# A change to a kernel

A Trainium2 kernel in Tile for eight cores. Each change is traced through the code before it is run; then its result is given, and at the end why.

## The inputs

From the reference program:

~~~python
kernel_name = 'mk_xattn_ffn_d2_seqx_r8_54e696'
~~~

The reference program's inputs, by name, type and shape, before any split over the cores:

~~~text
x: bfloat16 [32, 128, 128]
ctx_1024: bfloat16 [32, 128, 128]
L0_xattn_w_q: bfloat16 [128, 128]
L0_xattn_b_q: bfloat16 [128]
L0_xattn_w_k: bfloat16 [128, 128]
L0_xattn_b_k: bfloat16 [128]
L0_xattn_w_v: bfloat16 [128, 128]
L0_xattn_b_v: bfloat16 [128]
L0_xattn_w_o: bfloat16 [128, 128]
L0_xattn_b_o: bfloat16 [128]
L0_ffn_gate_w: bfloat16 [8, 128]
L0_ffn_expert_w: bfloat16 [8, 128, 128]
L1_xattn_Wq: bfloat16 [128, 128]
L1_xattn_bq: bfloat16 [128]
L1_xattn_Wk: bfloat16 [128, 128]
L1_xattn_bk: bfloat16 [128]
L1_xattn_Wv: bfloat16 [128, 128]
L1_xattn_bv: bfloat16 [128]
L1_xattn_Wo: bfloat16 [128, 128]
L1_xattn_bo: bfloat16 [128]
L1_ffn_router_w: bfloat16 [128, 8]
L1_ffn_gate_proj: bfloat16 [8, 128, 352]
L1_ffn_up_proj: bfloat16 [8, 128, 352]
L1_ffn_down_proj: bfloat16 [8, 352, 128]
~~~

## The kernel

This version passes the check below.

~~~python
import heapq
import numpy as np
import concourse.bass as bass
import concourse.tile as tile
from concourse import mybir
from concourse.replica_groups import PhysicalAddress, get_dma_mask_from_physical, logical_to_physical_core_id
BF = mybir.dt.bfloat16
FH = mybir.dt.float16
F32 = mybir.dt.float32
U32 = mybir.dt.uint32
ACTF = mybir.ActivationFunctionType
ALU = mybir.AluOpType
PSUM = bass.MemoryType.PSUM
NB = 4
P = 128
H = 16
DH = 8
E = 8
F = 352
SCALE = float(1.0 / np.sqrt(8.0))
def input_shard_spec():
    ax = ("core_a", "core_b", "hbm")
    return {"x": (ax, None, None), "ctx_1024": (ax, None, None)}
def kernel(tc, ins, outs):
    nc = tc.nc
    out = outs[0]
    x_d, ctx_d = ins["x"], ins["ctx_1024"]
    hm = ((np.arange(P)[:, None] // DH) % 4 == np.arange(4)[None, :]).astype(np.float32)
    cst_d = nc.inline_tensor(np.concatenate([hm, np.tile(np.arange(8, dtype=np.float32), (P, 1))], axis=1), "c_f32")
    with (
        tc.tile_pool(name="const", bufs=1) as cp,
        tc.tile_pool(name="work", bufs=4) as wp,
        tc.tile_pool(name="ps", bufs=8, space=PSUM) as ps,
    ):
        def gen(shape, dt=F32):
            return ps.tile(shape, dt, name="g", tag="g")
        def wk(shape, dt, name, bufs=None):
            if bufs is None:
                return wp.tile(shape, dt, name=name, tag=name)
            return wp.tile(shape, dt, name=name, tag=name, bufs=bufs)
        cx = cp.tile([P, NB, P], BF, name="cx")
        nc.scalar.dma_start(out=cx[:], in_=ctx_d.rearrange("b t d -> t b d"))
        xb = cp.tile([P, NB, P], BF, name="xb")
        nc.sync.dma_start(out=xb[:], in_=x_d.rearrange("b t d -> t b d"))
        w0 = cp.tile([P, 4, P], BF, name="w0")
        names0 = ["L0_xattn_w_q", "L0_xattn_w_k", "L0_xattn_w_v", "L0_xattn_w_o"]
        nc.scalar.dma_start(out=w0[:, 1, :], in_=ins[names0[1]][:, :])
        cst = cp.tile([P, 12], F32, name="cst")
        nc.sync.dma_start(out=cst[:], in_=cst_d[:])
        hmask = cst[:, 0:4]
        iota8 = cst[:, 4:12]
        nc.sync.dma_start(out=w0[:, 0, :], in_=ins[names0[0]][:, :])
        nc.sync.dma_start(out=w0[:, 2, :], in_=ins[names0[2]][:, :])
        nc.sync.dma_start(out=w0[:, 3, :], in_=ins[names0[3]][:, :])
        bo = cp.tile([P, 2, P], BF, name="bo")
        nc.sync.dma_start(out=bo[:, 0, :], in_=ins["L0_xattn_b_o"][:].partition_broadcast(P))
        gw = cp.tile([E, P], BF, name="gw")
        nc.sync.dma_start(out=gw[:], in_=ins["L0_ffn_gate_w"][:, :])
        ew = cp.tile([P, E, P], BF, name="ew")
        nc.sync.dma_start(out=ew[:], in_=ins["L0_ffn_expert_w"].rearrange("e f h -> f e h"))
        w1 = cp.tile([P, 4, P], BF, name="w1")
        for i, n in enumerate(["L1_xattn_Wq", "L1_xattn_Wk", "L1_xattn_Wv", "L1_xattn_Wo"]):
            nc.sync.dma_start(out=w1[:, i, :], in_=ins[n][:, :])
        nc.sync.dma_start(out=bo[:, 1, :], in_=ins["L1_xattn_bo"][:].partition_broadcast(P))
        rw = cp.tile([P, E], BF, name="rw")
        nc.sync.dma_start(out=rw[:], in_=ins["L1_ffn_router_w"][:, :])
        wg = cp.tile([P, E * F + 32], BF, name="wg")
        wu = cp.tile([P, E * F + 32], BF, name="wu")
        nc.sync.dma_start(out=wg[:, :E * F].rearrange("d (e f) -> d e f", e=E),
                          in_=ins["L1_ffn_gate_proj"].rearrange("e d f -> d e f"))
        nc.sync.dma_start(out=wu[:, :E * F].rearrange("d (e f) -> d e f", e=E),
                          in_=ins["L1_ffn_up_proj"].rearrange("e d f -> d e f"))
        wd = cp.tile([P, E, 3, P], BF, name="wd")
        dn = ins["L1_ffn_down_proj"]
        nc.sync.dma_start(out=wd[:, :, 0, :], in_=dn[:, 0:128, :].rearrange("e f d -> f e d"))
        nc.sync.dma_start(out=wd[:, :, 1, :], in_=dn[:, 128:256, :].rearrange("e f d -> f e d"))
        nc.sync.dma_start(out=wd[:96, :, 2, :], in_=dn[:, 256:352, :].rearrange("e f d -> f e d"))
        if True:
            zero = cp.tile([P, 512], BF, name="zero")
            idb = cp.tile([P, P], BF, name="idb")
            idh = cp.tile([P, P], FH, name="idh")
            mhalf = cp.tile([P, NB], F32, name="mhalf")
            pb = cp.tile([P, 4], BF, name="pb")
            pbf = cp.tile([P, 4], F32, name="pbf")
            nc.vector.memset(zero[:], 0.0)
            nc.vector.memset(idb[:], 1.0)
            nc.vector.memset(mhalf[:], -0.5)
            nc.gpsimd.affine_select(out=idb[:], in_=idb[:], pattern=[[-1, P]], compare_op=ALU.is_equal, fill=0.0,
                                    base=0, channel_multiplier=1)
            for i, n in enumerate(["L0_xattn_b_q", "L0_xattn_b_v", "L1_xattn_bq", "L1_xattn_bv"]):
                nc.gpsimd.dma_start(out=pb[:, i:i + 1], in_=ins[n][:].unsqueeze(1))
            nc.vector.tensor_copy(idh[:], idb[:])
            warm = gen([P, 512])
            for _ in range(7):
                nc.tensor.matmul(warm[:], lhsT=zero[:, 0:P], rhs=zero[:], start=True, stop=True)
            cxT = cp.tile([P, NB, P], BF, name="cxT")
            w0T = cp.tile([P, 4, P], BF, name="w0T")
            W = [[w0T[:, i, :] for i in range(4)], [w1[:, i, :] for i in range(4)]]
            xn0 = cp.tile([P, NB, P], FH, name="xn0")
            xnT = cp.tile([P, NB, P], FH, name="xnT")
            mv0 = cp.tile([P, NB, 2], F32, name="mv0")
            rs0 = cp.tile([P, NB], F32, name="rs0")
            KT, V = [None] * 2, [None] * 2
            KT[0] = cp.tile([P, 4, NB * P], FH, name="ktm0")
            KT[1] = cp.tile([P, 4, NB * P], FH, name="ktm1")
            V[0] = cp.tile([P, NB, H, DH + 1], FH, name="v0")
            V[1] = cp.tile([P, NB, H, DH + 1], FH, name="v1")
            def stats0(b):
                st = wk([P, 6], F32, "st")
                nc.vector.bn_stats(out=st[:], in_=xb[:, b, :])
                nc.vector.bn_aggr(out=mv0[:, b, :], in_=st[:])
            def rstd0(b0, b1):
                nc.vector.tensor_scalar(rs0[:, b0:b1], mv0[:, b0:b1, 1], 1e-5, None, ALU.add)
                nc.gpsimd.tensor_tensor(rs0[:, b0:b1], rs0[:, b0:b1], mhalf[:, b0:b1], ALU.pow)
            def norm0(b):
                nc.vector.tensor_scalar(xn0[:, b, :], xb[:, b, :], mv0[:, b, 0:1], rs0[:, b:b + 1], ALU.subtract, ALU.mult)
            def transposed(src_aps, ident, dt):
                tp = gen([P, len(src_aps), P], dt)
                for i, s in enumerate(src_aps):
                    nc.tensor.transpose(tp[:, i, :], s, ident)
                return tp
            stats0(0)
            rstd0(0, 1)
            t_cx = transposed([cx[:, b, :] for b in range(NB)], idb[:], BF)
            nc.scalar.copy(cxT[:], t_cx[:])
            t_wk = transposed([w0[:, 1, :]], idb[:], BF)
            nc.vector.tensor_copy(w0T[:, 1:2, :], t_wk[:])
            t_wq = transposed([w0[:, 0, :]], idb[:], BF)
            nc.vector.tensor_copy(w0T[:, 0:1, :], t_wq[:])
            g_k = gen([P, NB * P])
            nc.tensor.matmul(g_k[:], lhsT=W[0][1], rhs=cxT[:].rearrange("p b t -> p (b t)"), start=True, stop=True)
            norm0(0)
            t_x0 = transposed([xn0[:, 0, :]], idh[:], FH)
            def keys0(lo, hi):
                for j in range(2):
                    nc.scalar.mul(KT[0][:, j, lo:hi], g_k[:, lo:hi], hmask[:, j:j + 1])
                for j in range(2, 4):
                    nc.vector.tensor_scalar(KT[0][:, j, lo:hi], g_k[:, lo:hi], hmask[:, j:j + 1], None, ALU.mult)
            keys0(0, P)
            nc.vector.tensor_copy(xnT[:, 0:1, :], t_x0[:])
            nc.gpsimd.tensor_copy(pbf[:, 0:2], pb[:, 0:2])
            for b in range(1, NB):
                stats0(b)
            rstd0(1, 4)
            t_wv = transposed([w0[:, 2, :]], idb[:], BF)
            nc.scalar.copy(w0T[:, 2:3, :], t_wv[:])
            t_wo = transposed([w0[:, 3, :]], idb[:], BF)
            keys0(P, NB * P)
            rall = cp.tile([P, 2, NB, H], F32, name="rall")
            ones = cp.tile([P, 1], F32, name="ones")
            nc.vector.memset(ones[:], 1.0)
            state = {"exp": 0, "router": 0}
            def need(*keys):
                while not all(state.get(k) for k in keys):
                    yield None, 0.05
            def setup1():
                nc.gpsimd.memset(V[0][:, :, :, DH:DH + 1], 1.0)
                g = gen([P, NB, H, DH])
                for b in range(NB):
                    nc.tensor.matmul(g[:, b, :, :].rearrange("p h d -> p (h d)"), lhsT=cxT[:, b, :], rhs=W[0][2],
                                     start=True, stop=True)
                yield "P", 0.4
                nc.vector.tensor_copy(V[0][:, :, :, 0:DH], g[:])
                state["v0"] = 1
                yield "V", 0.6
                for b in range(1, NB):
                    norm0(b)
                    yield "V", 0.22, "run"
                t_x = transposed([xn0[:, b, :] for b in range(1, NB)], idh[:], FH)
                yield "P", 0.2
                nc.vector.tensor_copy(xnT[:, 1:NB, :], t_x[:])
                state["xnT"] = 1
                yield "V", 0.3
                nc.scalar.copy(w0T[:, 3:4, :], t_wo[:])
                state["wo"] = 1
                yield "A", 0.2
            ewT = cp.tile([P, E, P], BF, name="ewT")
            gwT = cp.tile([P, E], BF, name="gwT")
            cmask = cp.tile([P, P], BF, name="cmask")
            def setup2():
                yield None, 2.0
                tp = gen([P, E], BF)
                nc.tensor.transpose(tp[:], gw[:], idb[:E, :E])
                nc.vector.tensor_copy(gwT[:], tp[:])
                state["gw"] = 1
                nc.gpsimd.memset(cmask[:], 0.0)
                nc.gpsimd.affine_select(out=cmask[:], in_=cmask[:], pattern=[[1, P]], compare_op=ALU.is_ge, fill=-1e30,
                                        base=0, channel_multiplier=-1)
                nc.gpsimd.tensor_copy(pbf[:, 2:4], pb[:, 2:4])
                nc.gpsimd.memset(every[:], 0.0)
                state["cc"] = comm.__enter__()
                nc.gpsimd.memset(wg[:, E * F:], 0.0)
                nc.gpsimd.memset(wu[:, E * F:], 0.0)
                yield "G", 4.0, "bg"
                for k in range(2):
                    tp = gen([P, 4, P], BF)
                    for i in range(4):
                        nc.tensor.transpose(tp[:, i, :], ew[:, 4 * k + i, :], idb[:])
                    yield "P", 0.45
                    nc.vector.tensor_copy(ewT[:, 4 * k:4 * k + 4, :], tp[:])
                    state["ew%d" % k] = 1
                    yield "V", 0.33
                kt = cp.tile([P, NB * P], FH, name="kt1")
                g = gen([P, NB * P])
                nc.tensor.matmul(g[:], lhsT=W[1][1], rhs=cxT[:].rearrange("p b t -> p (b t)"), start=True, stop=True)
                yield "P", 0.43
                nc.scalar.copy(kt[:], g[:])
                yield "A", 0.48
                for j in range(4):
                    nc.vector.tensor_scalar(KT[1][:, j, :], kt[:], hmask[:, j:j + 1], None, ALU.mult)
                    yield "V", 0.26
                nc.gpsimd.memset(V[1][:, :, :, DH:DH + 1], 1.0)
                g = gen([P, NB, H, DH])
                for b in range(NB):
                    nc.tensor.matmul(g[:, b, :, :].rearrange("p h d -> p (h d)"), lhsT=cxT[:, b, :], rhs=W[1][2],
                                     start=True, stop=True)
                yield "P", 0.43
                nc.scalar.copy(V[1][:, :, :, 0:DH], g[:])
                state["kv1"] = 1
                yield "A", 0.48
            def layernorm(src, dst):
                st = wk([P, 6], F32, "st")
                nc.vector.bn_stats(out=st[:], in_=src)
                mv = wk([P, 2], F32, "mv")
                yield "V", 0.2
                nc.vector.bn_aggr(out=mv[:], in_=st[:])
                yield "V", 0.08
                rs = wk([P, 1], F32, "rs")
                nc.gpsimd.tensor_scalar(rs[:], mv[:, 1:2], 1e-5, None, ALU.add)
                nc.gpsimd.tensor_tensor(rs[:], rs[:], mhalf[:, 0:1], ALU.pow)
                yield "G", 0.78
                nc.vector.tensor_scalar(dst, src, mv[:, 0:1], rs[:], ALU.subtract, ALU.mult)
                yield "V", 0.3
            def attention(l, b, xT, exact):
                q = gen([P, P])
                nc.tensor.matmul(q[:], lhsT=W[l][0], rhs=xT, start=True, stop=True)
                yield "P", 0.06
                qT = wk([P, P], FH, "qT")
                if l == 0:
                    nc.vector.tensor_scalar(qT[:], q[:], pbf[:, 2 * l:2 * l + 1], None, ALU.add)
                    yield "V", 0.26
                else:
                    nc.scalar.activation(qT[:], q[:], ACTF.Identity, bias=pbf[:, 2 * l:2 * l + 1])
                    yield "A", 0.25
                pr = wk([P, H, P], BF, "pr")
                if exact:
                    px = wk([P, H, P], FH, "px", 1)
                    sx = wk([P, 4, P], F32, "sx", 1)
                    mx = wk([P, H], F32, "mx", 1)
                    for g4 in range(4):
                        r = slice(32 * g4, 32 * g4 + 32)
                        s = gen([P, 4, P])
                        if l == 1:
                            nc.tensor.matmul(s[:], lhsT=cmask[:], rhs=idb[:].unsqueeze(1).broadcast_to([P, 4, P]),
                                             start=True, stop=False, skip_group_check=True)
                        nc.tensor.matmul(s[:], lhsT=qT[r, :], rhs=KT[l][r, :, b * P:(b + 1) * P],
                                         start=(l == 0), stop=True, skip_group_check=True)
                        m4 = mx[:, 4 * g4:4 * g4 + 4]
                        nc.vector.tensor_reduce(out=m4, in_=s[:], axis=mybir.AxisListType.X, op=ALU.max)
                        nc.vector.tensor_tensor(sx[:], s[:], m4.unsqueeze(2).broadcast_to([P, 4, P]), ALU.subtract)
                        nc.scalar.activation(px[:, 4 * g4:4 * g4 + 4, :], sx[:], ACTF.Exp, scale=SCALE)
                        tp = gen([P, 4, P], FH)
                        for j in range(4):
                            nc.tensor.transpose(tp[:, j, :], px[:, 4 * g4 + j, :], idh[:])
                        nc.vector.tensor_copy(pr[:, 4 * g4:4 * g4 + 4, :], tp[:])
                else:
                    ss = []
                    for g4 in range(4):
                        s = gen([P, 4, P])
                        if l == 1 and g4 >= 2:
                            nc.tensor.matmul(s[:], lhsT=idb[:], rhs=cmask[:].unsqueeze(1).broadcast_to([P, 4, P]),
                                             start=True, stop=False, skip_group_check=True)
                        ss.append(s)
                    for j in range(4):
                        for g4 in range(4):
                            r = slice(32 * g4, 32 * g4 + 32)
                            nc.tensor.matmul(ss[g4][:, j, :], lhsT=KT[l][r, j, b * P:(b + 1) * P], rhs=qT[r, :],
                                             start=(l == 0 or g4 < 2), stop=True, skip_group_check=True)
                    yield "P", 0.35 + 0.5 * l
                    for g4 in range(4):
                        ph = pr[:, 4 * g4:4 * g4 + 4, :]
                        nc.scalar.activation(ph, ss[g4][:], ACTF.Exp, scale=0.5 * SCALE)
                        yield ("A", 0.48, "run") if g4 < 3 else ("A", 0.48)
                        if l == 1 and g4 < 2:
                            nc.gpsimd.affine_select(out=ph, in_=ph, pattern=[[0, 4], [1, P]], compare_op=ALU.is_ge, fill=0.0,
                                                    base=0, channel_multiplier=-1)
                            yield "G", 0.58, "bg"
                yield from need("kv1" if l else "v0")
                o = gen([P, H, DH + 1])
                for h in range(H):
                    nc.tensor.matmul(o[:, h, :], lhsT=pr[:, h, :], rhs=V[l][:, b, h, :], start=True, stop=True)
                yield "P", 0.45
                rc = rall[:, l, b, :]
                nc.vector.reciprocal(rc, o[:, :, DH])
                on = wk([P, H, DH], FH, "on")
                if l == 1:
                    state["att"] += 1
                nc.vector.tensor_tensor(on[:], o[:, :, 0:DH], rc.unsqueeze(2).broadcast_to([P, H, DH]), ALU.mult)
                yield "V", 0.5
                tp = gen([P, P], FH)
                nc.tensor.transpose(tp[:], on[:].rearrange("p h d -> p (h d)"), idh[:])
                y = gen([P, P])
                nc.tensor.matmul(y[:], lhsT=idb[:], rhs=bo[:, l, :], start=True, stop=False)
                if l == 0:
                    nc.tensor.matmul(y[:], lhsT=idb[:], rhs=xb[:, b, :], start=False, stop=False)
                yield "P", 0.18
                oT = wk([P, P], FH, "oT")
                if l == 0:
                    nc.vector.tensor_scalar(oT[:], tp[:], pbf[:, 2 * l + 1:2 * l + 2], None, ALU.add)
                    yield "V", 0.2
                else:
                    nc.scalar.activation(oT[:], tp[:], ACTF.Identity, bias=pbf[:, 2 * l + 1:2 * l + 2])
                    yield "A", 0.25
                yield from need("wo")
                nc.tensor.matmul(y[:], lhsT=oT[:], rhs=W[l][3], start=False, stop=True)
                yield "P", 0.06
                return y
            def transpose1(src, dst):
                tp = gen([P, P], FH)
                nc.tensor.transpose(tp[:], src, idh[:])
                yield "P", 0.06
                nc.scalar.copy(dst, tp[:])
                yield "A", 0.16
            def diagonals(w8):
                dg = wk([P, E, P], FH, "dg")
                for k in range(2):
                    nc.gpsimd.affine_select(out=dg[:, 4 * k:4 * k + 4, :], in_=w8[:, 4 * k:4 * k + 4].unsqueeze(2).broadcast_to([P, 4, P]),
                                            pattern=[[0, 4], [-1, P]], compare_op=ALU.is_equal, fill=0.0, base=0, channel_multiplier=1)
                    yield ("G", 0.58, "run") if k == 0 else ("G", 0.58)
                return dg
            x3 = cp.tile([P, NB, P], F32, name="x3")
            flag = cp.tile([1, 1], mybir.dt.int32, name="flag")
            state["att"] = 0
            x3nT = cp.tile([P, NB, P], FH, name="x3nT")
            xw = [cp.tile([P, E, 2, P], FH, name="xw%d" % i) for i in range(2)]
            fin = cp.tile([P, NB, P], BF, name="fin")
            def batch(b, exact=False):
                if b:
                    yield from need("xnT")
                y = yield from attention(0, b, xnT[:, b, :], exact)
                x1 = wk([P, P], F32, "x1")
                nc.scalar.copy(x1[:], y[:])
                yield "A", 0.16, "bg"
                xn = wk([P, P], FH, "xn")
                yield from layernorm(y[:], xn[:])
                xT = wk([P, P], FH, "xT")
                yield from transpose1(xn[:], xT[:])
                yield from need("gw", "ew0", "ew1")
                gs = gen([P, E])
                nc.tensor.matmul(gs[:], lhsT=xT[:], rhs=gwT[:], start=True, stop=True)
                yield "P", 0.05
                m8 = wk([P, 8], F32, "m8")
                nc.vector.max(out=m8[:], in_=gs[:])
                yield "V", 0.08
                i8 = wk([P, 8], U32, "i8")
                nc.vector.max_index(out=i8[:], in_max=m8[:], in_values=gs[:])
                ys = wk([P, E, P], FH, "xe")
                yv = []
                for k in range(2):
                    g = gen([P, 4, P])
                    nc.tensor.matmul(g[:].rearrange("p e t -> p (e t)"), lhsT=xT[:],
                                     rhs=ewT[:, 4 * k:4 * k + 4, :].rearrange("p e t -> p (e t)"), start=True, stop=True)
                    yv.append(g)
                yield "P", 0.43, "bg"
                yield "V", 0.08
                oh = wk([P, E], FH, "oh")
                nc.vector.tensor_tensor(oh[:], iota8, i8[:, 0:1].broadcast_to([P, E]), ALU.is_equal)
                yield "V", 0.08
                nc.scalar.copy(ys[:, 0:4, :], yv[0][:])
                yield "A", 0.48, "bg"
                nc.vector.tensor_copy(ys[:, 4:8, :], yv[1][:])
                yield "V", 0.6, "bg"
                dg = yield from diagonals(oh[:])
                y = gen([P, P])
                nc.tensor.matmul(y[:], lhsT=idh[:], rhs=xn[:], start=True, stop=False)
                for e in range(E):
                    nc.tensor.matmul(y[:], lhsT=dg[:, e, :], rhs=ys[:, e, :], start=False, stop=(e == E - 1))
                yield "P", 0.5
                x2 = wk([P, P], F32, "x2")
                nc.vector.tensor_tensor(x2[:], y[:], x1[:], ALU.add)
                yield "V", 0.2
                xn = wk([P, P], FH, "xn")
                yield from layernorm(x2[:], xn[:])
                xT = wk([P, P], FH, "xT")
                yield from transpose1(xn[:], xT[:])
                yield from need("kv1")
                y = yield from attention(1, b, xT[:], exact)
                nc.vector.tensor_tensor(x3[:, b, :], y[:], x2[:], ALU.add)
                yield "V", 0.2
                state["exp"] += 1
                xn = wk([P, P], FH, "xn")
                yield from layernorm(x3[:, b, :], xn[:])
                yield from transpose1(xn[:], x3nT[:, b, :])
                rs = gen([P, E])
                nc.tensor.matmul(rs[:], lhsT=x3nT[:, b, :], rhs=rw[:], start=True, stop=True)
                yield "P", 0.05
                m8 = wk([P, 8], F32, "m8")
                nc.vector.max(out=m8[:], in_=rs[:])
                yield "V", 0.08
                i8 = wk([P, 8], U32, "i8")
                nc.vector.max_index(out=i8[:], in_max=m8[:], in_values=rs[:])
                df = wk([P, 2], F32, "df")
                nc.vector.tensor_tensor(df[:, 0:1], m8[:, 0:1], m8[:, 1:2], ALU.subtract)
                yield "V", 0.2
                nc.scalar.activation(df[:, 1:2], df[:, 0:1], ACTF.Tanh, scale=0.5)
                yield "A", 0.1, "bg"
                oh2 = wk([P, 2, E], F32, "oh2")
                nc.vector.tensor_tensor(oh2[:], iota8.unsqueeze(1).broadcast_to([P, 2, E]),
                                        i8[:, 0:2].unsqueeze(2).broadcast_to([P, 2, E]), ALU.is_equal)
                hd = wk([P, 2, E], F32, "hd")
                nc.gpsimd.tensor_tensor(hd[:, 0, :], oh2[:, 0, :], oh2[:, 1, :], ALU.subtract)
                nc.gpsimd.tensor_tensor(hd[:, 1, :], oh2[:, 0, :], oh2[:, 1, :], ALU.add)
                yield "V", 0.1
                yield "G", 0.35
                w8f = wk([P, E], F32, "w8f")
                nc.vector.scalar_tensor_tensor(w8f[:], hd[:, 0, :], df[:, 1:2], hd[:, 1, :], ALU.mult, ALU.add)
                w8 = wk([P, E], FH, "w8")
                nc.vector.tensor_scalar(w8[:], w8f[:], 0.5, None, ALU.mult)
                yield "V", 0.3
                dg = yield from diagonals(w8[:])
                for k in range(2):
                    g = gen([P, 4, P])
                    nc.tensor.matmul(g[:].rearrange("p e t -> p (e t)"), lhsT=xn[:],
                                     rhs=dg[:, 4 * k:4 * k + 4, :].rearrange("p e t -> p (e t)"), start=True, stop=True)
                    yield "P", 0.22
                    dst = xw[b // 2][:, 4 * k:4 * k + 4, b % 2, :]
                    if k == 0:
                        nc.scalar.copy(dst, g[:])
                        yield "A", 0.48, "bg"
                    else:
                        nc.vector.tensor_copy(dst, g[:])
                        yield "V", 0.6
                state["router"] += 1
            def guard():
                while state["att"] < NB:
                    yield None, 0.3
                ra = rall[:].rearrange("p l b h -> p (l b h)")
                bad = cp.tile([P, P], F32, name="bad")
                bc = cp.tile([P, 1], F32, name="bc")
                nc.vector.tensor_scalar(bad[:], ra, 1e12, None, ALU.is_lt)
                nc.vector.scalar_tensor_tensor(bad[:], ra, 1e-20, bad[:], ALU.is_gt, ALU.mult, accum_out=bc[:])
                yield "V", 0.6
                g = gen([1, 1])
                nc.tensor.matmul(g[:], lhsT=bc[:], rhs=ones[:], start=True, stop=True)
                yield "P", 0.1
                nc.vector.tensor_copy(flag[:], g[:])
                yield "V", 0.1
                state["flagged"] = 1
                state["flag"] = nc.values_load(flag[0:1, 0:1], engines=[mybir.EngineType.PE, mybir.EngineType.Activation, mybir.EngineType.DVE, mybir.EngineType.Pool], min_val=0, max_val=P * P)
            def moe(hf):
                while state["exp"] < NB or state["router"] < 2 * hf + 2 or (hf and not state.get("half")):
                    yield None, 0.3
                yield from experts(hf)
                if hf == 0:
                    yield from need("flagged")
                    with tc.If(state["flag"] < P * P + 1):
                        for b in range(NB):
                            for _ in batch(b, True):
                                pass
                        for _ in experts(0):
                            pass
                    state["half"] = 1
                send(hf)
            def experts(hf):
                xT = x3nT[:, 2 * hf:2 * hf + 2, :].rearrange("p b t -> p (b t)")
                pend = None
                y = None
                def down(u, hh):
                    for k in range(2):
                        e, i = divmod(2 * u + k, 3)
                        kk = 96 if i == 2 else 128
                        for t in range(2):
                            nc.tensor.matmul(y[:, t, :], lhsT=hh[:kk, k, 128 * t:128 * t + 128], rhs=wd[:kk, e, i, :],
                                             start=(u == 0 and k == 0 and t == 0), stop=(u == 11 and k == 1), skip_group_check=True)
                for u in range(12):
                    gp = gen([P, 2, 256])
                    for k in range(2):
                        e, i = divmod(2 * u + k, 3)
                        c = e * F + 128 * i
                        nc.tensor.matmul(gp[:, k, :], lhsT=wg[:, c:c + 128], rhs=xT, start=True, stop=True)
                    sg = wk([P, 2, 256], FH, "sg", 3)
                    nc.scalar.activation(sg[:], gp[:], ACTF.Silu)
                    up = gen([P, 2, 256])
                    for k in range(2):
                        e, i = divmod(2 * u + k, 3)
                        c = e * F + 128 * i
                        nc.tensor.matmul(up[:, k, :], lhsT=wu[:, c:c + 128],
                                         rhs=xw[hf][:, e, :, :].rearrange("p b t -> p (b t)"), start=True, stop=True)
                    yield "P", 0.55
                    hh = wk([P, 2, 256], FH, "hh", 4)
                    nc.vector.tensor_tensor(hh[:], up[:], sg[:], ALU.mult)
                    if pend is not None:
                        if y is None:
                            y = gen([P, 2, P])
                        down(*pend)
                        yield "P", 0.3
                    pend = (u, hh)
                down(*pend)
                nc.vector.tensor_tensor(fin[:, 2 * hf:2 * hf + 2, :], y[:], x3[:, 2 * hf:2 * hf + 2, :], ALU.add)
                yield "V", 0.4
            every = cp.tile([P, 2, 8, 2 * P], BF, name="every")
            def route(arm, src, dst):
                first = arm.logical - arm.logical % 8
                ps, pd = (logical_to_physical_core_id(first + r, arm.node_id_4, trn_type="TRN2") for r in (src, dst))
                return PhysicalAddress.from_phys(pd, node_id=arm.node_id_4), get_dma_mask_from_physical(ps, pd)
            def send(hf):
                for arm in tc.SwitchCoreId([mybir.EngineType.Pool]):
                    rank = arm.logical % 8
                    to, engines = route(arm, rank, 0)
                    state["cc"].remote_dma(every[:, hf, rank, :], fin[:, 2 * hf:2 * hf + 2, :].rearrange("p b d -> p (b d)"),
                                  remote_sem=state["cc"].sems[hf], pid=to.pnc, routing_id=to.rid, dma_engine_mask=engines)
                    if rank == 0:
                        n = sum(route(arm, r, 0)[1].bit_count() for r in range(8))
                        state["cc"].wait_inc(state["cc"].sems[hf], n, acquire=[every[:, hf]])
                eng = (nc.sync, nc.sync if hf == 0 else nc.scalar)
                for k in range(2):
                    eng[k].dma_start(out=out.rearrange("(r b) t d -> b t r d", r=8)[2 * hf + k],
                                     in_=every[:, hf, :, P * k:P * k + P])
            comm = tc.collective(replica_groups=[list(range(8))], shared_outs=[every[:]], sems=2)
            with tc.manual_schedule(engines={mybir.EngineType.PE, mybir.EngineType.Activation, mybir.EngineType.DVE, mybir.EngineType.Pool}):
                free = {"P": 0.0, "A": 0.0, "V": 0.0, "G": 0.0, None: 0.0}
                heap = [(0.0, 8, setup1()), (0.0, 9, setup2())] + [(2.0 * b, b, batch(b)) for b in range(NB)]
                heap += [(1.0, 9.5, guard()), (1.0, 10, moe(0)), (1.0, 11, moe(1))]
                heapq.heapify(heap)
                while heap:
                    t, k, gen_ = heapq.heappop(heap)
                    while state["exp"] < NB and free["P"] + 0.8 < t:
                        nc.tensor.matmul(warm[:], lhsT=zero[:, 0:P], rhs=zero[:], start=True, stop=True)
                        free["P"] += 0.5
                    try:
                        e, dt, *kind = next(gen_)
                    except StopIteration:
                        continue
                    done = (t if e is None else max(t, free[e])) + dt
                    free[e] = done
                    heapq.heappush(heap, (t if kind == ["bg"] else done if kind == ["run"] else done + 0.18, k, gen_))
        comm.__exit__(None, None, None)
~~~

## The check

Each version is built for the chip and then run in the instruction-level simulator with its race detector on. The run must end, and the outputs must be finite and agree with the reference within bounds. A version can fail by a data race, a semaphore race, a deadlock, NaN or inf, wrong values, a read of memory that it has not written, or a refusal by the build. The simulator fills memory that was never written with NaN and refuses most reads of bytes that still belong to an earlier tile. Tile gives a tile its slot at its first write; tiles of one tag take their slots in the order in which the code first writes them, while other ready work may be reordered; a deadlock over slots is found when the kernel is built. The race detector takes semaphore waits and drains, with what follows from them, as order. Queue order serves between TensorE's matmuls and transposes, except in the row-tile case below; on another engine it does not order a compute instruction's write after an earlier compute instruction's read, whatever the distance. It also counts as data races, when nothing orders them, two engines on one PSUM bank and 32-partition quadrant, reads included; two matmuls from different row tiles of one tiling mode into one bank and quadrant; and two Pool instructions in which different Q7 cores both read or both write the same 16 partitions, the cores being counted from each operand's start partition. A wait on an engine's compute instruction covers its earlier compute instructions. Most reads of SBUF or PSUM bytes last written under another tensor's name are refused, padding included.

## Change 1, to the kernel above

~~~diff
--- before.py
+++ after.py
@@ -1,4 +1,5 @@
 import heapq
+from types import SimpleNamespace
 import numpy as np
 import concourse.bass as bass
 import concourse.tile as tile
@@ -231,7 +232,7 @@
                 yield "G", 0.78
                 nc.vector.tensor_scalar(dst, src, mv[:, 0:1], rs[:], ALU.subtract, ALU.mult)
                 yield "V", 0.3
-            def attention(l, b, xT, exact):
+            def attention(l, B, xT, exact):
                 q = gen([P, P])
                 nc.tensor.matmul(q[:], lhsT=W[l][0], rhs=xT, start=True, stop=True)
                 yield "P", 0.06
@@ -253,7 +254,7 @@
                         if l == 1:
                             nc.tensor.matmul(s[:], lhsT=cmask[:], rhs=idb[:].unsqueeze(1).broadcast_to([P, 4, P]),
                                              start=True, stop=False, skip_group_check=True)
-                        nc.tensor.matmul(s[:], lhsT=qT[r, :], rhs=KT[l][r, :, b * P:(b + 1) * P],
+                        nc.tensor.matmul(s[:], lhsT=qT[r, :], rhs=B.K[l][r, :, :],
                                          start=(l == 0), stop=True, skip_group_check=True)
                         m4 = mx[:, 4 * g4:4 * g4 + 4]
                         nc.vector.tensor_reduce(out=m4, in_=s[:], axis=mybir.AxisListType.X, op=ALU.max)
@@ -274,7 +275,7 @@
                     for j in range(4):
                         for g4 in range(4):
                             r = slice(32 * g4, 32 * g4 + 32)
-                            nc.tensor.matmul(ss[g4][:, j, :], lhsT=KT[l][r, j, b * P:(b + 1) * P], rhs=qT[r, :],
+                            nc.tensor.matmul(ss[g4][:, j, :], lhsT=B.K[l][r, j, :], rhs=qT[r, :],
                                              start=(l == 0 or g4 < 2), stop=True, skip_group_check=True)
                     yield "P", 0.35 + 0.5 * l
                     for g4 in range(4):
@@ -288,9 +289,9 @@
                 yield from need("kv1" if l else "v0")
                 o = gen([P, H, DH + 1])
                 for h in range(H):
-                    nc.tensor.matmul(o[:, h, :], lhsT=pr[:, h, :], rhs=V[l][:, b, h, :], start=True, stop=True)
+                    nc.tensor.matmul(o[:, h, :], lhsT=pr[:, h, :], rhs=B.V[l][:, h, :], start=True, stop=True)
                 yield "P", 0.45
-                rc = rall[:, l, b, :]
+                rc = B.rc[l]
                 nc.vector.reciprocal(rc, o[:, :, DH])
                 on = wk([P, H, DH], FH, "on")
                 if l == 1:
@@ -302,7 +303,7 @@
                 y = gen([P, P])
                 nc.tensor.matmul(y[:], lhsT=idb[:], rhs=bo[:, l, :], start=True, stop=False)
                 if l == 0:
-                    nc.tensor.matmul(y[:], lhsT=idb[:], rhs=xb[:, b, :], start=False, stop=False)
+                    nc.tensor.matmul(y[:], lhsT=idb[:], rhs=B.xb, start=False, stop=False)
                 yield "P", 0.18
                 oT = wk([P, P], FH, "oT")
                 if l == 0:
@@ -332,12 +333,19 @@
             flag = cp.tile([1, 1], mybir.dt.int32, name="flag")
             state["att"] = 0
             x3nT = cp.tile([P, NB, P], FH, name="x3nT")
-            xw = [cp.tile([P, E, 2, P], FH, name="xw%d" % i) for i in range(2)]
+            xw = cp.tile([P, E, NB, P], FH, name="xw")
             fin = cp.tile([P, NB, P], BF, name="fin")
-            def batch(b, exact=False):
+            def operands(b):
+                c = slice(b * P, b * P + P)
+                return SimpleNamespace(xnT=xnT[:, b, :], xb=xb[:, b, :], K=[k[:, :, c] for k in KT], V=[v[:, b] for v in V],
+                                       rc=[rall[:, l, b, :] for l in range(2)],
+                                       x3=x3[:, b, :], x3nT=x3nT[:, b, :], xw=xw[:, :, b, :])
+            def batch(b, B=None):
+                exact = B is not None
                 if b:
                     yield from need("xnT")
-                y = yield from attention(0, b, xnT[:, b, :], exact)
+                B = B or operands(b)
+                y = yield from attention(0, B, B.xnT, exact)
                 x1 = wk([P, P], F32, "x1")
                 nc.scalar.copy(x1[:], y[:])
                 yield "A", 0.16, "bg"
@@ -384,15 +392,15 @@
                 xT = wk([P, P], FH, "xT")
                 yield from transpose1(xn[:], xT[:])
                 yield from need("kv1")
-                y = yield from attention(1, b, xT[:], exact)
-                nc.vector.tensor_tensor(x3[:, b, :], y[:], x2[:], ALU.add)
+                y = yield from attention(1, B, xT[:], exact)
+                nc.vector.tensor_tensor(B.x3, y[:], x2[:], ALU.add)
                 yield "V", 0.2
                 state["exp"] += 1
                 xn = wk([P, P], FH, "xn")
-                yield from layernorm(x3[:, b, :], xn[:])
-                yield from transpose1(xn[:], x3nT[:, b, :])
+                yield from layernorm(B.x3, xn[:])
+                yield from transpose1(xn[:], B.x3nT)
                 rs = gen([P, E])
-                nc.tensor.matmul(rs[:], lhsT=x3nT[:, b, :], rhs=rw[:], start=True, stop=True)
+                nc.tensor.matmul(rs[:], lhsT=B.x3nT, rhs=rw[:], start=True, stop=True)
                 yield "P", 0.05
                 m8 = wk([P, 8], F32, "m8")
                 nc.vector.max(out=m8[:], in_=rs[:])
@@ -423,7 +431,7 @@
                     nc.tensor.matmul(g[:].rearrange("p e t -> p (e t)"), lhsT=xn[:],
                                      rhs=dg[:, 4 * k:4 * k + 4, :].rearrange("p e t -> p (e t)"), start=True, stop=True)
                     yield "P", 0.22
-                    dst = xw[b // 2][:, 4 * k:4 * k + 4, b % 2, :]
+                    dst = B.xw[:, 4 * k:4 * k + 4, :]
                     if k == 0:
                         nc.scalar.copy(dst, g[:])
                         yield "A", 0.48, "bg"
@@ -454,13 +462,54 @@
                 if hf == 0:
                     yield from need("flagged")
                     with tc.If(state["flag"] < P * P + 1):
-                        for b in range(NB):
-                            for _ in batch(b, True):
-                                pass
-                        for _ in experts(0):
-                            pass
+                        again()
                     state["half"] = 1
                 send(hf)
+            def again():
+                sb = lambda shape, dt, name: cp.tile(shape, dt, name="again_" + name)
+                B = SimpleNamespace(xnT=sb([P, P], FH, "xnT"), xb=sb([P, P], BF, "xb"), x3=sb([P, P], F32, "x3"),
+                                    x3nT=sb([P, P], FH, "x3nT"), xw=sb([P, E, P], FH, "xw"),
+                                    K=[sb([P, 4, P], FH, "k%d" % l) for l in range(2)],
+                                    V=[sb([P, H, DH + 1], FH, "v%d" % l) for l in range(2)],
+                                    rc=[sb([P, H], F32, "rc%d" % l) for l in range(2)])
+                A = SimpleNamespace(**{k: [v[:] for v in t] if isinstance(t, list) else t[:] for k, t in vars(B).items()})
+                cpy = nc.vector.tensor_copy
+                with tc.For_i(0, NB, 1) as i:
+                    one = lambda t: t[:, bass.ds(i, 1), :].rearrange("p b d -> p (b d)")
+                    cpy(A.xnT, one(xnT))
+                    cpy(A.xb, one(xb))
+                    for l in range(2):
+                        cpy(A.K[l], KT[l][:, :, bass.ds(i * P, P)])
+                        cpy(A.V[l], V[l][:, bass.ds(i, 1), :, :].rearrange("p b h d -> p (b h) d"))
+                    for _ in batch(0, A):
+                        pass
+                    cpy(one(x3), A.x3)
+                    cpy(one(x3nT), A.x3nT)
+                    cpy(xw[:, :, bass.ds(i, 1), :].rearrange("p e b d -> p e (b d)"), A.xw)
+                acc = sb([P, 2, P], F32, "acc")
+                g1, u1 = sb([P, 384], BF, "g1"), sb([P, 384], BF, "u1")
+                d1, w1 = sb([P, 3, P], BF, "d1"), sb([P, 2 * P], FH, "w1")
+                cpy(acc[:], x3[:, 0:2, :])
+                with tc.For_i(0, E, 1) as e:
+                    cpy(g1[:], wg[:, bass.ds(e * F, 384)])
+                    cpy(u1[:], wu[:, bass.ds(e * F, 384)])
+                    cpy(d1[:], wd[:, bass.ds(e, 1), :, :].rearrange("p e i d -> p (e i) d"))
+                    cpy(w1[:], xw[:, bass.ds(e, 1), 0:2, :].rearrange("p e b d -> p (e b d)"))
+                    y = gen([P, 2, P])
+                    for i in range(3):
+                        kk = 96 if i == 2 else 128
+                        gu = gen([P, 2, 256])
+                        nc.tensor.matmul(gu[:, 0, :], lhsT=g1[:, 128 * i:128 * i + 128],
+                                         rhs=x3nT[:, 0:2, :].rearrange("p b t -> p (b t)"), start=True, stop=True)
+                        nc.tensor.matmul(gu[:, 1, :], lhsT=u1[:, 128 * i:128 * i + 128], rhs=w1[:], start=True, stop=True)
+                        sg = wk([P, 2, 256], FH, "sg", 3)
+                        nc.scalar.activation(sg[:, 0, :], gu[:, 0, :], ACTF.Silu)
+                        nc.vector.tensor_tensor(sg[:, 1, :], gu[:, 1, :], sg[:, 0, :], ALU.mult)
+                        for t in range(2):
+                            nc.tensor.matmul(y[:, t, :], lhsT=sg[:kk, 1, 128 * t:128 * t + 128], rhs=d1[:kk, i, :],
+                                             start=(i == 0 and t == 0), stop=(i == 2), skip_group_check=True)
+                    nc.vector.tensor_tensor(acc[:], y[:], acc[:], ALU.add)
+                cpy(fin[:, 0:2, :], acc[:])
             def experts(hf):
                 xT = x3nT[:, 2 * hf:2 * hf + 2, :].rearrange("p b t -> p (b t)")
                 pend = None
@@ -485,7 +534,7 @@
                         e, i = divmod(2 * u + k, 3)
                         c = e * F + 128 * i
                         nc.tensor.matmul(up[:, k, :], lhsT=wu[:, c:c + 128],
-                                         rhs=xw[hf][:, e, :, :].rearrange("p b t -> p (b t)"), start=True, stop=True)
+                                         rhs=xw[:, e, 2 * hf:2 * hf + 2, :].rearrange("p b t -> p (b t)"), start=True, stop=True)
                     yield "P", 0.55
                     hh = wk([P, 2, 256], FH, "hh", 4)
                     nc.vector.tensor_tensor(hh[:], up[:], sg[:], ALU.mult)
~~~

### Trace

1. Hunks in order.
 - An import of `SimpleNamespace` is added.
 - `attention` takes an operand bundle `B` in place of `b`. The reads of `KT`, `V`, `rall` and `xb` become `B.K`, `B.V`, `B.rc` and `B.xb`.
 - `xw` becomes one tile `[P, E, NB, P]` FH in place of two `[P, E, 2, P]` tiles. `operands(b)` slices the shared tiles.
 - `batch` takes `B`, and `exact` now means that a bundle was handed in. `x3`, `x3nT` and `xw` go through the bundle.
 - The body of `tc.If` becomes `again()`, which has two `For_i` loops, staging tiles `again_*` in `cp`, and PSUM tag `g`.
 - `experts` reads `xw[:, e, 2 * hf:2 * hf + 2, :]`.

2. Does the fast path still name the same bytes? For b=0, `k[:, :, c]` is columns 0:128 of each of the 4 planes, and `B.K[l][r, j, :]` is the former `KT[l][r, j, 0:128]`. For b=3 the slice is 384:512. `v[:, b]` then `[:, h, :]` equals `V[l][:, b, h, :]`. `rc`, `xb`, `x3` and `x3nT` match likewise. `operands` names all of these lazily, after `need`, and makes only views. Nothing changes here.

3. Is the merged `xw` correct in layout? One partition holds 8·4·128 FH = 8192 bytes, the same as the two old tiles together. In `experts(1)`, `xw[:, e, 2:4, :]` has b step 128, so `(b t)` merges to 256 contiguous elements, the same N. The write `B.xw[:, 4 * k:4 * k + 4, :]` is `[P, 4, P]` with step 512 and matches `g`. This closes on the shapes.

4. Does the `If` body run at all? `flag` is a count of good entries, at most 128·128 = 16384, and the condition is `state["flag"] < P * P + 1`, that is, below 16385. It is always true, so every instruction of `again()` executes.

5. First loop, trips i=0, 2, 3. `one(xnT)` at i=3 is columns 384:512 of 512, in range. `KT[l][:, :, bass.ds(i * P, P)]` at i=3 ends at 512. `V[l][:, ds(i,1), :, :]` has b step 144 and h step 9, so `(b h)` merges. Every source has a writer: `xnT` from `t_x0` and `t_x`, `KT[0]` from `keys0`, `KT[1]` from `setup2`, and the `V` ones columns from the two memsets. `exp` ≥ 4 before `moe(0)` goes on means that every batch has passed `kv1`. No unwritten byte is read there.

6. Inside the loop, `batch(0, A)` runs once in the trace. `B or operands(b)` keeps A, since a namespace is truthy. The `need` keys `gw`, `ew0`, `ew1`, `kv1`, `v0` and `wo` are all set, so no generator spins. `A.x3`, `A.x3nT` and `A.xw` are written in the batch before they are copied out: `A.xw` in two halves (k=0 by ScalarE, k=1 by VectorE), 8 experts in all. `router` now rises by 1 instead of 4. `moe(1)` needs 4 and the four fast batches supply that alone, so it cannot starve. If it starts one batch early, `again()` has already filled all four columns of `xw`.

7. Second loop, weights. `wg[:, bass.ds(e * F, 384)]`: e=0 reads 0:384; e=4 reads 1408:1792; e=7 reads 2464:2848. The tile has 2816+32 = 2848 columns, and the last 32 are set by `nc.gpsimd.memset(wg[:, E * F:], 0.0)`, with the same line for `wu`. In bounds and written. Chunk i=2 takes columns 256:384, of which the last 32 belong to the next expert or the pad; only `sg[:96, ...]` is used afterwards.

8. The third copy: `cpy(d1[:], wd[:, bass.ds(e, 1), :, :].rearrange("p e i d -> p (e i) d"))`. It takes 128 partitions × 3 × 128. Who writes those bytes?
 - `wd[:, :, 0, :]` and `wd[:, :, 1, :]` are loaded on all 128 partitions.
 - The third load is `nc.sync.dma_start(out=wd[:96, :, 2, :], in_=dn[:, 256:352, :]...)`, so only partitions 0–95.
 - No memset touches `wd`; the pads that the code zeroes are those of `wg` and `wu` alone.
 - So `wd[96:128, e, 2, :]` is never written for any e, and the copy reads 32 × 128 such elements already at e=0.
 - The old `down` read only `wd[:kk, e, i, :]` with kk=96 for i=2, so it never met these rows.

9. Would the unwritten rows reach the output? The down matmul uses `d1[:kk, i, :]` with kk=96 at i=2, so rows 96–127 of plane 2 stay out of `y`, `acc` and `fin`. The value would be harmless, but the read is not: the memory there is NaN fill, VectorE reads it in a plain copy and writes NaN into `d1`.

10. `w1` copy: the slice has e size 1 with step 512, and b, d with steps 128 and 1. Merging `(e b d)` needs a size-1 dim to be ignored; the printed lines do not show how the builder treats it. The local `w1` shadows the weight tile only inside `again`; `W` already holds the weight's slices.

11. PSUM in the second loop. `gu` is 2·256 fp32 = 2 KiB, one bank. The two matmuls there have `start=True` on disjoint columns, and neither accumulates. In `y` only i=0, t=0 carries the start. As the Trainium skill's PSUM page states, the clear covers the bank, so t=1 at i=0 overwrites, and later trips accumulate. Operands `sg` FH and `d1` BF pair as `hh` and `wd` did. At most two tags' worth are live (`y` plus a few `gu`) against 8 slots.

12. Loop barriers: `manual_schedule` lists four engines, and `For_i` uses an all-engine back edge. The printed lines do not decide how SP takes part inside the `If`, so nothing is concluded from it.

13. Weighing. The one fault fixed by the printed lines is step 8: on every schedule the first trip of the expert loop copies 32 partitions of `wd` plane 2 that nothing has written. The forecast is a refused read of never-written memory, although the same event could be reported as a NaN on the way. Steps 10 and 12 leave smaller, unsettled chances of a refusal by the build.

Verdict before the run: it reads memory that it has not written, or goes out of bounds (chance of passing: 9 in 100).

### Result

The version read memory that it had not written, or went out of bounds.

~~~text
concourse.bass_interp.WorkerFailure: Worker process crashed during simulation: 1 (exit code 1), 2 (exit code 1), 3 (exit code 1), 4 (exit code 1), 5 (exit code 1), 6 (exit code 1), 7 (exit code 1), 8 (exit code 1)
Worker 1 raised RuntimeError: Attempt to read data for sbuf tensor wd_132 (id: 17) accessed memory that's partially uninitialized
(The other workers' errors are in this exception's `raised`, and on stderr.)
~~~

## Trying a fix

Step 8 found this: `wd_132` is the tile `wd`, whose partitions 96 to 127 of plane 2 have no writer, and the full-height copy into `d1` reads them. The repair must copy only loaded rows; splitting that line does so and touches no shared tile.

~~~diff
--- before.py
+++ after.py
@@ -494,5 +494,6 @@
                     cpy(g1[:], wg[:, bass.ds(e * F, 384)])
                     cpy(u1[:], wu[:, bass.ds(e * F, 384)])
-                    cpy(d1[:], wd[:, bass.ds(e, 1), :, :].rearrange("p e i d -> p (e i) d"))
+                    cpy(d1[:, 0:2, :], wd[:, bass.ds(e, 1), 0:2, :].rearrange("p e i d -> p (e i) d"))
+                    cpy(d1[:96, 2:3, :], wd[:96, bass.ds(e, 1), 2:3, :].rearrange("p e i d -> p (e i) d"))
                     cpy(w1[:], xw[:, bass.ds(e, 1), 0:2, :].rearrange("p e b d -> p (e b d)"))
                     y = gen([P, 2, P])
~~~

Both copies now read only rows that the three loads of `wd` write, and the matmul with `kk` = 96 reads only the rows of `d1` that the second copy fills. No space is added. The new merge of a size-1 `e` with two planes resembles the one for `w1`, which the build took. What remains is a fault in the expert loop or after it, such as a race or wrong values, that the crash hid; a pass is likelier. Chance of passing: 77 in 100.

The patched version passed the check.

The pass confirms that the split copy stays within the loaded rows of `wd` and that the size-1 merges build; no later fault was hidden in the expert loop. The outputs are within bounds in the simulator; the patched version was not run on a chip. The patch cures the unwritten read with one more copy per trip, keeps the whole change and leaves no second place to mend. The try's "must copy only loaded rows" is too strong: giving the missing rows of `wd` a writer, such as a memset, would also meet the rule.

## Why change 1 failed

The rule comes from the check: a VectorE copy that reads memory that the version has not written fails, whether or not its value is used later. Before the change, `wd[:kk, e, i, :]` with `kk = 96 if i == 2 else 128` kept every read within the loaded rows.

On a chip the copy would only move stale bytes into `d1[96:, 2, :]`, which `d1[:kk, i, :]` never uses, so by the code the result is unharmed; only the checker objects.

The trace in hindsight. Step 8 decided it, and step 9 rightly kept the rows out of the output. Its "writes NaN into `d1`" did not happen: the simulator refused the read itself. Step 1 lists `rall` among the reads, but `nc.vector.reciprocal(rc, o[:, :, DH])` writes that slice. Step 2's "after `need`" is false for batch 0, where `if b:` skips the wait; `operands` makes only views, so nothing follows from it. Step 6 holds: `state["router"] += 1` and `state["exp"] += 1` are traced once in `again()` against four times before. An early start of `moe(1)` is possible, since three fast batches and `again()` bring `router` to 4, and `half` is set only after `again()` has filled `xw`. Step 11's "8 slots" agrees with `bufs=8`, but its "two tags' worth" is false: `y` and `gu` share the one tag `g`. Step 10's size-1 merge was left open; the patched version keeps the `w1` copy, so it builds. Step 12 concluded nothing; the patched version keeps the four-engine list and both loops and passes, so neither is a fault under the check.

To carry over. When a copy stages a whole tile where earlier code read `[:kk]` slices, compare the copy's whole range, partitions and columns alike, with what has been written, even if the extra elements are never used later.
